# A change to a kernel

A Trainium2 kernel in raw Bass for eight cores. Each change is traced through the code before it is run; then its result is given, and at the end why.

## The inputs

The reference program's inputs, by name, type and shape, before any split over the cores:

~~~text
x: float32 [2, 128, 256]
ctx_1024: float32 [2, 2048, 128]
L0_xattn_Wq: float32 [256, 2048]
L0_xattn_Wk: float32 [128, 2048]
L0_xattn_Wv: float32 [128, 2048]
L0_xattn_Wo: float32 [2048, 256]
L0_xattn_gq: float32 [128]
L0_xattn_gk: float32 [128]
L0_attn_w_in: float32 [256, 768]
L0_attn_b_in: float32 [768]
L0_attn_w_out: float32 [256, 256]
L0_attn_b_out: float32 [256]
L0_ffn_w1: float32 [1024, 256]
L0_ffn_b1: float32 [1024]
L0_ffn_ln_g: float32 [1024]
L0_ffn_ln_b: float32 [1024]
L0_ffn_w2: float32 [256, 1024]
L0_ffn_b2: float32 [256]
L1_xattn_Wq: float32 [256, 256]
L1_xattn_bq: float32 [256]
L1_xattn_Wk: float32 [128, 256]
L1_xattn_bk: float32 [256]
L1_xattn_Wv: float32 [128, 256]
L1_xattn_bv: float32 [256]
L1_xattn_Wkv_dca: float32 [128, 512]
L1_xattn_bkv_dca: float32 [512]
L1_xattn_qn_w: float32 [16]
L1_xattn_qn_b: float32 [16]
L1_xattn_kn_w: float32 [16]
L1_xattn_kn_b: float32 [16]
L1_xattn_kn_dca_w: float32 [16]
L1_xattn_kn_dca_b: float32 [16]
L1_xattn_Wo: float32 [256, 256]
L1_xattn_bo: float32 [256]
L1_attn_qkv: float32 [256, 768]
L1_attn_o_proj: float32 [256, 256]
L1_attn_gamma: float32 [256]
L1_attn_beta: float32 [256]
L1_ffn_router_w: float32 [16, 256]
L1_ffn_expert_bias: float32 [16]
L1_ffn_gate_proj: float32 [16, 256, 224]
L1_ffn_up_proj: float32 [16, 256, 224]
L1_ffn_down_proj: float32 [16, 224, 256]
~~~

## The kernel

This version passes the check below. Parts that the changes do not touch are left out, as marked.

~~~python
from contextlib import ExitStack
import numpy as np
import concourse.bass as bass
from concourse import mybir
F32 = mybir.dt.float32
F32R = mybir.dt.float32r
BF16 = mybir.dt.bfloat16
ALU = mybir.AluOpType
ACT = mybir.ActivationFunctionType
AX = mybir.AxisListType
P = 128
EPS = 1e-5
def build(nc, a, out):
    B, S, D = a["x"].shape
    KV = a["ctx_1024"].shape[1]
    C = a["ctx_1024"].shape[2]
    H = 16
    HD0 = a["L0_xattn_gq"].shape[0]
    NC = KV // P
    KC = D // P
# ... lines 21 to 25 left out
    with ctx:
# ... lines 27 to 30 left out
        ps = ctx.enter_context(nc.psum_tensor("ps", [P, 8, 512], F32))
        ident = sb("ident", [P, P])
        ones = sb("ones", [P, P])
# ... lines 34 to 89 left out
        HD = D // H
        QUAD_ROWS = 32
# ... lines 92 to 106 left out
        SA_VW = HD + 2
# ... lines 108 to 153 left out
        TILE = P // HD
        KBLOCKS = H // TILE * NC // 4
        TBLOCKS = NC // 4
# ... lines 157 to 173 left out
        xb_khi = [at("xb_khi0", 64 * KB, [P, NC * P], F32R), at("xb_khi1", 32 * KB, [P, NC * P], F32R)]
        xb_k = [at("xb_k0", 72 * KB, [P, NC * P]), at("xb_k1", 112 * KB, [P, NC * P])]
        xb_klo = [at("xb_klo0", 72 * KB, [P, NC * P], F32R), at("xb_klo1", 112 * KB, [P, NC * P], F32R)]
        xb_v = at("xb_v", 44 * KB, [P, NC, HD + H * VW])
        xb_wq = at("xb_wq", 24 * KB, [P, KC, D])
        xb_bq = sb("xb_bq", [P, D])
        xb_vec = sb("xb_vec", [P, 6, HD])
        xb_gain = sb("xb_gain", [P, 2, HD])
# ... lines 182 to 189 left out
        xb_qhi = at("xb_qhi", 80 * KB, [P, 2, 2, S], F32R)
        xb_qlo = at("xb_qlo", 82 * KB, [P, 2, 2, S], F32R)
        pair_mask = sb("pair_mask", [P, 2])
        xb_q = at("xb_q", 104 * KB, [P, D])
        xb_t = at("xb_t", 105 * KB, [P, D])
        xb_qk = at("xb_qk", 106 * KB, [P, D])
# ... lines 196 to 207 left out
        xb_s32 = sb("xb_s32", [P, 4, KC * H])
        xb_d32 = at("xb_d32", 102.5 * KB, [P, 4, H])
        xb_den = sb("xb_den", [P, H])
        def quarter(ap, r):
            return ap.rearrange("p (g r n) -> p g r n", r=4, n=P)[:, :, r, :]
        def v_heads(c):
            return xb_v[:, c:c + 2, HD - 1:HD - 1 + H * VW].rearrange("p c (h d) -> p c h d", d=VW)[:, :, :, 0:HD]
        def heads(ap):
            return ap.rearrange("p (h d) -> p h d", d=HD)
        SCORE_BANKS = (4, 6, 2)
# ... lines 218 to 262 left out
        semaphores = {
# ... lines 264 to 333 left out
            "small_psum": "TensorE: the gains in a row, their largest everywhere, the mean sizes everywhere",
            "wq_quant": "DVE: the scales, then each third of a matrix's rounding",
            "wqT_loaded": "DMA: the first, then the second ternary weights transposed",
            "ff_ss_done": "ACT: the squares of a half of the normed inner stream summed",
            "ff_r_done": "Pool: the factor of the layernorm and 1/RMS of its result, then the stream with the outer bias, then 1/RMS of the second quantisation's rows",
            "ff_q_done": "DVE: the stream rounded, then a half of the inner stream",
            "ff_qT_psum": "TensorE: a part of it transposed",
            "ff_qT_done": "DVE: it clipped, in bf16",
            "ff_h_psum": "TensorE: a half of the inner products",
            "ff_h_done": "DVE: a half scaled, with its bias, then a half times 1 + tanh, twice its silu",
            "ff_silu": "ACT: the tanh of half of it",
            "ff_gelu": "ACT: a half's gelu",
            "ff_lnvar": "DVE: mean and variance of the inner layernorm",
            "ff_lnrstd": "Pool: its 1/deviation",
            "ff_normed": "DVE: a half through the inner layernorm",
            "xb_wkv_loaded": "DMA: the second cross attention's weights of k and v, its gains, q's bias, k's and v's in a row, then its weights of q",
            "xb_d_loaded": "DMA: the last rows, their weights, the output's and the biases of k and v everywhere",
            "xb_w_split": "DVE: the weights of k (centred) and v in high and low parts, then k's bias centred",
            "xb_q_ready": "DVE: q's gains times k's and the shift of the scores, then Wq and bq centred",
            "xb_bk_psum": "TensorE: k's bias in a column",
            "xb_bk_done": "ACT: it in SBUF, the bank is read",
            "xb_k_psum": "TensorE: a block of centred k, transposed",
            "xb_k_sq": "ACT: its squares",
            "xb_k_kept": "ACT: the block with its bias in SBUF, its bank is read",
            "xb_k_var": "TensorE: the means of four blocks' squares over the heads, a block in each quadrant",
            "xb_k_dev": "ACT: the deviations of four blocks, the bank is read",
            "xb_k_rstd": "DVE: their reciprocals, then the low part of them with a block's in its own columns",
            "xb_rk_done": "ACT: a block's reciprocals in its own columns, then the high part of all four",
            "xb_k_spread": "TensorE: four blocks' reciprocals at a quarter of their keys, in all rows of the heads",
            "xb_k_norm": "DVE: those quarters of the blocks times them, the bank is read",
            "xb_k_high": "ACT, for the last four DVE: their high part",
            "xb_k_low": "Pool, for the last four DVE: their low part, in place of the blocks",
            "xb_v_psum": "TensorE: two chunks of v",
            "xb_v_done": "ACT: them in SBUF, the bank is read",
            "xb_const": "Pool: the constants around v, then the order of the experts",
            "xb_q_psum": "TensorE: q, centred",
            "xb_q_sq": "ACT: its squares",
            "xb_q_ss": "DVE: their sums",
            "xb_q_sqrt": "ACT: the deviations",
            "xb_q_done": "DVE: q with its gains, for the last rows",
            "xb_qk_done": "DVE: q times k's gains",
            "xb_qT_psum": "TensorE: it transposed, eight heads in a bank's quarter",
            "xb_qT_high": "DVE: eight heads' high part, even and odd heads apart",
            "xb_qT_low": "DVE: their low part",
            "xb_s_psum": "TensorE: four heads' scores with two chunks",
            "xb_p_done": "ACT: their exponentials, the banks are read",
            "xb_pv_done": "TensorE: their sums, xb_p is read",
            "xb_oh_done": "DVE: four heads' sums in SBUF, the bank is read",
            "xb_ohT_psum": "TensorE: them transposed",
            "xb_o_done": "DVE: four heads divided (their bank is read), or half of the heads added to the last rows' part",
            "xb_oT_psum": "TensorE: half of the heads transposed",
            "xb_oT_done": "DVE: them in SBUF",
            "xb_last_psum": "TensorE: the next step for the last rows, in the bank that holds no sums",
            "xb_last_copied": "DVE: that result (k and q one after the other) in SBUF",
            "xb_kd_ss": "DVE: the last rows' squares of k summed",
            "xb_kd_rstd": "Pool: 1/deviation of their k",
            "xb_kdm_done": "DVE: their k and v masked head by head",
            "xb_sd_centred": "DVE: their scores less the maxima, bank 0 is read",
            "xb_pd_exp": "ACT: the exponentials of those",
            "xb_pd_done": "DVE: their probabilities",
            "xb_od_done": "DVE: their part of the heads with v's bias, bank 1 is read",
            "sb_w_loaded": "DMA: the single-headed attention's weights",
            "sb_w_psum": "TensorE: Wq, Wk or Wv of it transposed, then Wq times Wk transposed, then Wv times Wo",
            "sb_w_done": "ACT: that in SBUF, its bank is read",
            "sb_vo_done": "DVE: the single head\'s product of v and o in SBUF",
            "sb_rstd_done": "Pool: the factor of its two norms",
            "sb_psum": "TensorE: its next product",
            "sb_act": "ACT: its next result",
            "sb_dve": "DVE: its next result",
# ... lines 403 to 418 left out
        M = {name: sem(name) for name in semaphores}
        block = ctx.enter_context(nc.Block())
        @block.sync
        def _(sp):
            def load_context(first, last, loaded):
                sp.dma_start(ctx_nat[:, first:last, 0:C],
                             a["ctx_1024"][0].rearrange("(p c) d -> p c d", c=NC)[:, first:last, :]).then_inc(M[loaded], 16)
# ... lines 426 to 455 left out
            sp.dma_start(xb_bq[:, :], a["L1_xattn_bq"].rearrange("(o n) -> o n", o=1).to_broadcast([P, D])).then_inc(M["xb_wkv_loaded"], 16)
# ... lines 457 to 459 left out
            for j in range(KC):
                for q in range(P // QUAD_ROWS):
                    first = q % 2 * 2 * QUAD_ROWS + j * QUAD_ROWS
                    sp.dma_start(w_out[first:first + QUAD_ROWS, q // 2, :],
                                 a["L0_attn_w_out"][j * P + q * QUAD_ROWS:j * P + (q + 1) * QUAD_ROWS, :]).then_inc(M["sa_w_loaded"], 16)
# ... lines 465 to 503 left out
            sp.wait_ge(M["xb_k_psum"], KBLOCKS)
# ... lines 505 to 512 left out
            sp.wait_ge(M["sb_w_psum"], 1)
            for j, name in enumerate(("L1_attn_gamma", "L1_attn_beta")):
                sp.dma_start(sb_g[:, j, :], a[name].rearrange("(o n) -> o n", o=1).to_broadcast([P, D])).then_inc(M["sb_w_loaded"], 16)
            sp.wait_ge(M["xb_q_psum"], 1)
            sp.wait_ge(M["sb_w_psum"], 5)
# ... lines 518 to 526 left out
        def _(pool):
            links = [0]
            def chained(ins):
                links[0] += 1
                ins.then_inc(M["pool_chain"], 1)
                pool.wait_ge(M["pool_chain"], links[0])
            pool.memset(neg_half[:, :], -0.5).then_inc(M["const_made"], 1)
            pool.memset(ones[:, :], 1.0).then_inc(M["const_made"], 1)
# ... lines 535 to 541 left out
            for q in range(P // R):
                pool.tensor_copy(mo_sum[q * R:(q + 1) * R, :], ident[q * R:(q + 1) * R, q * R:(q + 1) * R]).then_inc(M["const_made"], 1)
# ... lines 544 to 572 left out
            for g in range(TBLOCKS):
                rows = head_rows[g * QUAD_ROWS:(g + 1) * QUAD_ROWS, :]
# ... lines 575 to 591 left out
            def k_low(b):
                r = b % 4
                pool.wait_ge(M["xb_k_high"], b + 1)
                pool.tensor_tensor(quarter(xb_klo[b // 4][:, :], r), quarter(xb_k[b // 4][:, :], r), quarter(xb_khi[b // 4][:, :], r).bitcast(F32), ALU.subtract).then_inc(M["xb_k_low"], 1)
# ... lines 596 to 623 left out
        def _(act):
            def xnT_copy(k):
                act.wait_ge(M["xT_psum"], k + 1)
                act.activation(xnT[:, :, :], ps[:, (5, 0, 6)[k], 0:KC * B * S].rearrange("p (k s) -> p k s", k=KC), ACT.Copy).then_inc(M["xnT_ready"], 1)
            def context_high(j):
                act.wait_ge(M["ctxT_psum"], j + 1)
                act.activation(ctxT_hi[:, 4 * j:4 * j + 4, :], ps[:, CTX_BANKS[j], :], ACT.Copy).then_inc(M["ctxT_hi_done"], 1)
            def query_part(c):
# ... lines 632 to 638 left out
                elif c < 6:
                    for j in (2 * (c - 4), 2 * (c - 4) + 1):
                        act.wait_ge(M["wkT_psum"], j + 1)
                        act.activation(wkT[:, G * j:G * j + G, :], ps[:, 4 + j, :], ACT.Copy).then_inc(M["wkT_done"], 1)
                elif c < 8:
                    if c == 6:
                        act.wait_ge(M["gains_done"], 1)
                    for j in (2 * (c - 6), 2 * (c - 6) + 1):
                        act.wait_ge(M["qT_psum"], j + 1)
                        act.activation(qT[:, G * j:G * j + G, :], ps[:, 4 + j % 2, :], ACT.Copy, scale=gqk[:, 0:1]).then_inc(M["qT_done"], 1)
                elif c < 12:
# ... lines 650 to 653 left out
                    act.activation(q3_hi[:, 0, G * j:G * j + G, :], ps[:, 6 + j % 2, :].rearrange("p (h s) -> p h s", h=G),
                                   ACT.Copy).then_inc(M["q3_hi_done"], 1)
# ... lines 656 to 665 left out
            def weights_high(g):
                r = slice(g * 512, (g + 1) * 512)
                act.wait_ge(M[("wk_loaded", "wk2_loaded", "sa_w_loaded", "sa_w_loaded")[g]], 16)
                act.activation(wk_hi[:, r], wk[:, r], ACT.Copy).then_inc(M["q_squared"], 1)
# ... lines 670 to 693 left out
            for j, kind in O_STEPS:
                if kind == "oT":
                    act.wait_ge(M["oT_psum"], j + 1)
                    act.activation(oT[:, G * j:G * j + G, :], ps[:, j % 2, :], ACT.Copy).then_inc(M["oT_done"], 1)
                elif kind == "aT":
                    act.wait_ge(M["aT_psum"], j + 1)
                    act.activation(aT_hi[:, G * j:G * j + G, :], ps[:, 2 + j % 2, :], ACT.Copy).then_inc(M["aT_done"], 1)
            def k_squares(b):
                act.wait_ge(M["xb_k_kept"], b + 1)
                act.activation(xb_sq[b // 4][:, b % 4, :], xb_k[b // 4][:, b % 4 * 512:b % 4 * 512 + 512], ACT.Square).then_inc(M["xb_k_sq"], 1)
# ... lines 704 to 712 left out
            def k_columns(t):
                act.wait_ge(M["xb_k_rstd"], 2 * t + 1)
                for g in range(TBLOCKS):
                    act.activation(xb_rk[:, g, :], xb_dev[:, :], ACT.Copy, scale=quad_mask[:, g:g + 1]).then_inc(M["xb_rk_done"], 1)
                act.wait_ge(M["xb_rk_done"], 5 * t + TBLOCKS)
                if t > 0:
                    act.wait_ge(M["xb_k_spread"], TBLOCKS)
                act.activation(xb_rk_hi[:, :, :], xb_rk[:, :, :], ACT.Copy).then_inc(M["xb_rk_done"], 1)
            def k_high(b):
                act.wait_ge(M["xb_k_norm"], b + 1)
                act.activation(quarter(xb_khi[b // 4][:, :], b % 4), quarter(xb_k[b // 4][:, :], b % 4), ACT.Copy).then_inc(M["xb_k_high"], 1)
            def values(u):
# ... lines 725 to 727 left out
                act.activation(v_heads(2 * u), ps[:, u % 2, :].rearrange("p (c h d) -> p c h d", c=2, d=HD), ACT.Copy).then_inc(M["xb_v_done"], 1)
            def single_head_copy(n):
                act.wait_ge(M["sb_w_psum"], n + 1)
                act.activation((sb_wT + [sb_qk])[n][:, :, :], ps[:, SB_BANKS[n], :].rearrange("p (k d) -> p k d", k=KC), ACT.Copy).then_inc(M["sb_w_done"], 1)
            act.wait_ge(M["xb_bk_psum"], 1)
            act.activation(xb_bkT[:, :], ps[:, 5, 0:2], ACT.Copy).then_inc(M["xb_bk_done"], 1)
# ... lines 734 to 745 left out
            for q in range(4):
# ... lines 747 to 751 left out
                if q == 0:
                    act.wait_ge(M["sa_v_psum"], 1)
                    act.activation(sa_v[:, 0:H * SA_VW].rearrange("p (h d) -> p h d", d=SA_VW)[:, :, 0:HD], ps[:, 1, 0:D].rearrange("p (h d) -> p h d", h=H), ACT.Copy).then_inc(M["sa_v_done"], 1)
# ... lines 755 to 760 left out
            act.activation(sa_oT[:, :, :], ps[:, 5, 0:D].rearrange("p (k s) -> p k s", k=KC), ACT.Copy).then_inc(M["sa_oT_done"], 1)
            k_keep(7)
            for b in range(TBLOCKS, KBLOCKS):
# ... lines 764 to 769 left out
            halves = [slice(t * HALF, (t + 1) * HALF) for t in range(2)]
# ... lines 771 to 778 left out
            single_head_copy(0)
# ... lines 780 to 783 left out
            values(5)
            k_columns(1)
            values(6)
            values(7)
            act.activation(xb_den[:, 0:1], eps2[:, 0:1], ACT.Sqrt)
            k_high(2)
            single_head_copy(1)
# ... lines 791 to 802 stand in the diff
                if m // 2 >= PBUFS:
                    act.wait_ge(M["xb_pv_done"], m // 2 - PBUFS + 1)
                bank = SCORE_BANKS[m // 2 % 3]
                act.activation(xb_p[m // 2 % PBUFS][:, :, :], ps[:, bank:bank + 2, :], ACT.Exp, bias=xb_shift[:, 0:1]).then_inc(M["xb_p_done"], 1)
                if m == LAST_EXP:
                    act.wait_ge(M["xb_sd_centred"], 1)
                    act.activation(xb_pd[:, :], xb_pd[:, :], ACT.Exp, scale=SC).then_inc(M["xb_pd_exp"], 1)
            act.wait_ge(M["mo_psum"], 1)
            act.activation(mo_rT[:, :, :], ps[:, 2, 0:KC * E].rearrange("p (k e) -> p k e", k=KC), ACT.Copy).then_inc(M["mo_act"], 1)
            act.wait_ge(M["sb_psum"], 1)
            act.activation(sb_hT[:, :, :], ps[:, 0, 0:KC * S].rearrange("p (k s) -> p k s", k=KC), ACT.Copy).then_inc(M["sb_act"], 1)
            act.wait_ge(M["sb_psum"], 2)
            act.activation(sb_gT[:, :], ps[:, 1, 0:KC * R], ACT.Copy).then_inc(M["sb_act"], 1)
# ... lines 816 to 818 left out
            act.activation(sb_pT[:, :], ps[:, 5, 0:R], ACT.Copy).then_inc(M["sb_act"], 1)
            act.wait_ge(M["sb_psum"], 5)
            act.activation(sb_oT[:, :, :], ps[:, 6, 0:KC * R].rearrange("p (k r) -> p k r", k=KC), ACT.Copy).then_inc(M["sb_act"], 1)
            act.wait_ge(M["xT_psum"], 4)
            act.activation(mo_xnT[:, :, :], ps[:, 0, 0:KC * R].rearrange("p (k r) -> p k r", k=KC), ACT.Copy).then_inc(M["mo_act"], 1)
# ... lines 824 to 828 left out
            def product_copy(k):
# ... lines 830 to 832 left out
                act.activation(mo_aT[:, k % 2, :, :], ps[0:IP, 1 - k % 2, 0:IC * P].rearrange("p (i n) -> p i n", i=IC), ACT.Copy).then_inc(M["mo_aT_done"], 1)
# ... lines 834 to 840 left out
        def _(dve):
            links = [0]
            def chained(ins):
                links[0] += 1
                ins.then_inc(M["dve_chain"], 1)
                dve.wait_ge(M["dve_chain"], links[0])
            def layernorm(k, rstd_count, rows=P, meanwhile=None):
                for b in range(B):
# ... lines 849 to 851 left out
                    dve.bn_aggr(meanvar[0:rows, b, :], stats[0:rows, b, :]).then_inc(M["ln_var"], 1)
# ... lines 853 to 864 left out
            def context_low(j):
                dve.wait_ge(M["ctxT_hi_done"], j + 1)
                dve.tensor_tensor(ctxT_lo[:, 4 * j:4 * j + 4, :], ps[:, CTX_BANKS[j], :].rearrange("p (c k) -> p c k", c=4),
                                  ctxT_hi[:, 4 * j:4 * j + 4, :].bitcast(F32), ALU.subtract).then_inc(M["ctxT_lo_done"], 1)
            def query_part(c):
# ... lines 870 to 879 left out
                elif 8 <= c < 12:
                    j = c - 8
                    dve.wait_ge(M["q3_hi_done"], j + 1)
                    dve.tensor_tensor(q3_lo[:, 0, G * j:G * j + G, :], ps[:, 6 + j % 2, :].rearrange("p (h s) -> p h s", h=G),
                                      q3_hi[:, 0, G * j:G * j + G, :].bitcast(F32), ALU.subtract).then_inc(M["q3_lo_done"], 1)
# ... lines 885 to 892 left out
            def split_weights(g):
                r = slice(g * 512, (g + 1) * 512)
                dve.wait_ge(M["q_squared"], g + 1)
                dve.tensor_tensor(wk_lo[:, r], wk[:, r], wk_hi[:, r].bitcast(F32), ALU.subtract).then_inc(M["wk_split"], 1)
# ... lines 897 to 953 left out
            def split_output_weights(g):
# ... lines 955 to 957 left out
                dve.tensor_tensor(wo_lo[:, r, :], wo[:, r, :], wo_hi[:, r, :].bitcast(F32), ALU.subtract).then_inc(M["wk_split"], 1)
            def values_low(j):
                dve.wait_ge(M["aT_done"], j + 1)
                dve.tensor_tensor(aT_lo[:, G * j:G * j + G, :], ps[:, 2 + j % 2, :].rearrange("p (h s) -> p h s", h=G),
                                  aT_hi[:, G * j:G * j + G, :].bitcast(F32), ALU.subtract).then_inc(M["q3_lo_done"], 1)
            def per_head(ap, n):
                return ap.unsqueeze(2).to_broadcast([ap.shape[0], n, HD])
# ... lines 965 to 967 left out
            def preparation(step):
# ... lines 969 to 977 left out
                elif step == 3:
                    dve.tensor_tensor(by_head[1], wkv, by_head[0].bitcast(F32), ALU.subtract).then_inc(M["xb_w_split"], 1)
# ... lines 980 to 992 left out
                elif step == 8:
                    for w, means, n in ((xb_wq[:, :, :].rearrange("p k (h d) -> p (k h) d", d=HD), xb_s32[:, 2, 0:KC * H], KC * H),
                                        (heads(xb_bq[:, :]), xb_s32[:, 3, 0:H], H)):
                        dve.tensor_tensor(w, w, per_head(means, n), ALU.subtract).then_inc(M["xb_q_ready"], 1)
            def key_bias():
                bk = xb_bk_row[:, :].rearrange("p (h v d) -> p h v d", v=2, d=HD)[:, :, 0, :]
                head_means(xb_s32[0:1, 0, 0:H], bk, H)
                dve.tensor_tensor(heads(xb_bk_centred[:, :]), bk, per_head(xb_s32[0:1, 0, 0:H], H), ALU.subtract).then_inc(M["xb_w_split"], 1)
# ... lines 1001 to 1003 left out
            def k_reciprocals_low(t):
                dve.wait_ge(M["xb_rk_done"], 5 * (t + 1))
                if t > 0:
                    dve.wait_ge(M["xb_k_spread"], TBLOCKS)
                dve.tensor_tensor(xb_rk_lo[:, :, :], xb_rk[:, :, :], xb_rk_hi[:, :, :].bitcast(F32), ALU.subtract).then_inc(M["xb_k_rstd"], 1)
            def k_normalise(b):
                k = quarter(xb_k[b // 4][:, :], b % 4)
                dve.wait_ge(M["xb_k_spread"], b + 1)
                dve.tensor_tensor(k, k, ps[:, RK_BANKS[b], :].rearrange("p (g n) -> p g n", n=P), ALU.mult).then_inc(M["xb_k_norm"], 1)
# ... lines 1013 to 1078 left out
            def clipped(part, dst, src):
                dve.wait_ge(M["ff_qT_psum"], part)
# ... lines 1081 to 1102 left out
            for r in halves:
                chained(dve.scalar_tensor_tensor(out=ff_h2[:, 0, r], in0=ff_h[:, 0, r], scalar=ff_mv[:, 0, 0:1], in1=lng_all[:, r], op0=ALU.subtract, op1=ALU.mult))
# ... lines 1105 to 1108 left out
            quantise(1, ff_h2, ff_h, halves, lambda: k_normalise(2))
            k_reciprocals_low(1)
            for g in range(2):
                clipped(2 + g, ff_qT2[:, 4 * g:4 * g + 4, :], ps[:, 4 + g, :].rearrange("p (i s) -> p i s", s=S))
            scale_back(1)
            k_normalise(3)
            dve.wait_ge(M["y_psum"], 3)
            dve.scalar_tensor_tensor(out=x_sb[:, 0, :], in0=ps[:, 1, 0:D], scalar=ff_dq[:, 1, :], in1=x_sb[:, 0, :],
                                     op0=ALU.mult, op1=ALU.add).then_inc(M["x_updated"], 1)
# ... lines 1118 to 1133 stand in the diff
                for i in range(2):
                    last = dve.scalar_tensor_tensor(out=xb_qlo[:, t, i, :], in0=q, scalar=pair_mask[:, i:i + 1], in1=xb_qhi[:, t, i, :].bitcast(F32),
                                                    op0=ALU.mult, op1=ALU.subtract)
                last.then_inc(M["xb_qT_low"], 1)
            dve.wait_ge(M["xb_qT_psum"], 1)
            queries(0)
            dve.wait_ge(M["sb_w_psum"], 5)
            dve.tensor_copy(sb_vo[:, :, :], ps[:, SB_BANKS[4], :].rearrange("p (k d) -> p k d", k=KC)).then_inc(M["sb_vo_done"], 1)
            k_normalise(7)
            queries(1)
            def late_key_parts():
                for b in range(TBLOCKS, KBLOCKS):
                    dve.wait_ge(M["xb_k_norm"], b + 1)
                    dve.tensor_copy(quarter(xb_khi[1][:, :], b % 4), quarter(xb_k[1][:, :], b % 4)).then_inc(M["xb_k_high"], 1)
                for b in range(TBLOCKS, KBLOCKS):
                    k = quarter(xb_k[1][:, :], b % 4)
                    dve.wait_ge(M["xb_k_high"], b + 1)
                    dve.tensor_tensor(quarter(xb_klo[1][:, :], b % 4), k, quarter(xb_khi[1][:, :], b % 4).bitcast(F32), ALU.subtract).then_inc(M["xb_k_low"], 1)
            def query_gains():
                chained(dve.tensor_tensor(heads(xb_q[:, :]), heads(xb_q[:, :]), vec(xb_vec, 0), ALU.mult))
                dve.tensor_tensor(heads(xb_q[:, :]), heads(xb_q[:, :]), vec(xb_vec, 1), ALU.add).then_inc(M["xb_q_done"], 1)
            pd = heads(xb_pd[:, :])
            def last_rows(stage):
                if stage == 0:
                    dve.wait_ge(M["xb_last_psum"], 1)
                    dve.tensor_copy(xb_ydT[:, :, :], ps[:, 1, 0:DCA].unsqueeze(1).to_broadcast([P, 8, DCA])).then_inc(M["xb_last_copied"], 1)
                elif stage == 1:
                    dve.wait_ge(M["xb_last_psum"], 2)
                    chained(dve.tensor_tensor(xb_kd[:, :], ps[:, 1, :], xb_bd[:, :], ALU.add))
                    k, k2 = xb_kd[:, 0:D], xb_qk[:, :]
                    head_means(xb_d32[:, 0, :], heads(k), H)
                    chained(dve.tensor_tensor(heads(k), heads(k), per_head(xb_d32[:, 0, :], H), ALU.subtract))
                    chained(dve.tensor_tensor(k2, k, k, ALU.mult))
                    dve.tensor_reduce(xb_d32[:, 1, :], heads(k2), AX.X, ALU.add).then_inc(M["xb_kd_ss"], 1)
                elif stage == 5:
                    dve.wait_ge(M["xb_kd_rstd"], 1)
                    k = heads(xb_kd[:, 0:D])
                    chained(dve.tensor_tensor(k, k, per_head(xb_d32[:, 3, :], H), ALU.mult))
                    chained(dve.tensor_tensor(k, k, vec(xb_vec, 4), ALU.mult))
                    chained(dve.tensor_tensor(k, k, vec(xb_vec, 5), ALU.add))
# ... lines 1174 to 1179 left out
                elif stage == 8:
# ... lines 1181 to 1183 left out
                    dve.tensor_tensor(pd, sd, per_head(xb_d32[:, 0, :], H), ALU.subtract).then_inc(M["xb_sd_centred"], 1)
                elif stage == 10:
# ... lines 1186 to 1188 left out
                    dve.tensor_tensor(pd, pd, per_head(xb_d32[:, 2, :], H), ALU.mult).then_inc(M["xb_pd_done"], 1)
# ... lines 1190 to 1200 left out
            def outputs(n):
                dve.wait_ge(M["xb_ohT_psum"], n // 2 + 1)
                o = ps[:, n // 2, n % 2 * S:(n % 2 + 1) * S].rearrange("p (h d) -> p h d", h=QUAD)
                chained(dve.reciprocal(xb_den[:, n * QUAD:(n + 1) * QUAD], o[:, :, 2 * HD - 1]))
                dve.tensor_tensor(heads(xb_t[:, n * QUAD * HD:(n + 1) * QUAD * HD]), o[:, :, HD - 1:2 * HD - 1],
                                  per_head(xb_den[:, n * QUAD:(n + 1) * QUAD], QUAD), ALU.mult).then_inc(M["xb_o_done"], 1)
            def joined(kc):
                r = slice(kc * P, (kc + 1) * P)
                dve.wait_ge(M["xb_od_done"], 1)
                dve.wait_ge(M["xb_o_done"], (2, 5)[kc])
# ... lines 1211 to 1220 stand in the diff
            outputs(0)
            outputs(1)
            for stage in (10, 11, 12):
                last_rows(stage)
            joined(0)
            sums_copy(1)
# ... lines 1227 to 1232 left out
            def single_head_input():
                dve.wait_ge(M["ln_var"], 5 * B)
                dve.wait_ge(M["sb_w_loaded"], 64)
                chained(dve.scalar_tensor_tensor(out=sb_h[:, :], in0=x_sb[:, 0, :], scalar=meanvar[:, 0, 0:1], in1=sb_g[:, 0, :], op0=ALU.subtract, op1=ALU.mult))
# ... lines 1237 to 1255 left out
            dve.tensor_scalar(mo_s[:, :], mo_s[:, :], mo_m[:, 0:1], None, ALU.subtract).then_inc(M["mo_centred"], 1)
# ... lines 1257 to 1282 left out
        def _(pe):
# ... lines 1284 to 1340 left out
            def gains_part(c):
                if c == 10:
                    pe.wait_ge(M["gains_done"], 1)
                    pe.transpose(ps[0:1, 7, 0:P], gqk[:, :], ident[:, :]).then_inc(M["small_psum"], 1)
                elif c == 11:
                    pe.wait_ge(M["gains_done"], 2)
                    pe.matmul(ps[:, 7, 0:1], ones[0:1, :], gain_max[:, :], start=True, stop=True).then_inc(M["small_psum"], 1)
# ... lines 1348 to 1350 left out
            def scores(i):
# ... lines 1352 to 1361 left out
                for t in range(2):
                    c = b * NC + 2 * c2 + t
                    bank = score_bank(i) + t
# ... lines 1365 to 1397 left out
            def weight_sizes():
                pe.wait_ge(M["wabs_done"], 2 * SIZE_PARTS)
                pe.wait_ge(M["q3_lo_done"], NG)
                pe.matmul(ps[:, 7, 0:2 * SIZE_PARTS], ones[:, :], w_abs[:, :], start=True, stop=True).then_inc(M["small_psum"], 1)
            def weighted_sums(i):
# ... lines 1403 to 1409 left out
                for t in range(2):
                    c = b * NC + 2 * c2 + t
                    for h in range(G):
                        at = ps[:, 4 + 2 * (j % 2) + h // 2, (h % 2) * (C + 2):(h % 2) * (C + 2) + C + 1]
                        first = c2 == 0 and t == 0
# ... lines 1415 to 1472 left out
            def k_variances(t):
                pe.wait_ge(M["xb_k_sq"], TBLOCKS * (t + 1))
# ... lines 1475 to 1483 left out
            def k_spread(b):
                pe.wait_ge(M["mask_ready"], 3)
                pe.wait_ge(M["xb_k_rstd"], 2 * (b // 4 + 1))
                if b == 0:
                    pe.wait_ge(M["xb_k_kept"], 6)
                elif b == 1:
                    pe.wait_ge(M["sa_o_done"], 2)
                elif b == 2:
                    pe.wait_ge(M["x_updated"], 2)
                elif b == 3:
                    pe.wait_ge(M["xb_k_kept"], 5)
                elif b < 6:
                    pe.wait_ge(M["ff_qT_done"], 3)
                elif b == 6:
                    pe.wait_ge(M["xb_k_norm"], TBLOCKS + 1)
                else:
                    pe.wait_ge(M["xb_v_done"], VBLOCKS)
                for part in (xb_rk_hi, xb_rk_lo):
                    last = pe.matmul(ps[:, RK_BANKS[b], :], head_spread[:, b % 4 * P:(b % 4 + 1) * P], part[:, :, :],
                                     start=(part is xb_rk_hi), stop=(part is xb_rk_lo))
                last.then_inc(M["xb_k_spread"], 1)
# ... lines 1505 to 1532 left out
            for j in range(KC):
                pe.wait_ge(M["sa_qkT"], j + 1)
                pe.wait_ge(M["sa_km_done"], j + 1)
                for q in range(4):
                    rows = slice(q * QUAD_ROWS, (q + 1) * QUAD_ROWS)
# ... lines 1538 to 1542 left out
            pe.matmul(ps[:, 1, 0:D], ones[0:1, :], b_v_row[:, :], start=False, stop=True).then_inc(M["sa_v_psum"], 1)
# ... lines 1544 to 1552 left out
            for g in range(4):
                pe.wait_ge(M["sa_pT_done"], g + 1)
                for t in range(4):
                    first = (8 * (t // 2) + 2 * g + t % 2) * SA_VW
# ... lines 1557 to 1570 left out
            k_spread(0)
# ... lines 1572 to 1575 left out
            for b in range(1, TBLOCKS):
                k_spread(b)
# ... lines 1578 to 1580 left out
            pe.wait_ge(M["xb_k_kept"], KBLOCKS)
            pe.wait_ge(M["ff_q_done"], 1)
            for kc in range(KC):
                last = pe.transpose(ps[:, 2, kc * P:(kc + 1) * P], ff_q1[:, 0, kc * P:(kc + 1) * P], ident[:, :])
# ... lines 1585 to 1592 left out
                last.then_inc(M["ff_h_psum"], 1)
            def single_head_transpose(n):
                if n == 0:
                    pe.wait_ge(M["sb_w_loaded"], 32)
                else:
                    pe.wait_ge(M["sb_w_done"], n)
                for j in range(KC):
                    for kc in range(KC):
                        last = pe.transpose(ps[:, SB_BANKS[n], j * D + kc * P:j * D + (kc + 1) * P], sb_w[:, kc, n * D + j * P:n * D + (j + 1) * P], ident[:, :])
                last.then_inc(M["sb_w_psum"], 1)
            def single_head_product(n):
                pe.wait_ge(M["sb_w_done"], 2 + n)
                left, right = ((sb_wT[0], sb_wT[1]), (sb_wT[2], sb_wo))[n]
                for i in range(KC):
                    for j in range(KC):
                        last = pe.matmul(ps[:, SB_BANKS[3 + n], i * D:(i + 1) * D], left[:, j, i * P:(i + 1) * P], right[:, j, :], start=(j == 0), stop=(j == KC - 1))
                last.then_inc(M["sb_w_psum"], 1)
            for u in range(2, VBLOCKS):
                v_block(u)
                if u == 3:
                    single_head_transpose(0)
            single_head_transpose(1)
            pe.wait_ge(M["ff_h_done"], 2)
            warm_up(3, 4)
            for g in range(2):
                pe.wait_ge(M["ff_q_done"], 2 + g)
                for t in range(4):
                    last = pe.transpose(ps[:, 4 + g, t * P:(t + 1) * P], ff_h[:, 0, (4 * g + t) * P:(4 * g + t + 1) * P], ident[:, :])
                last.then_inc(M["ff_qT_psum"], 1)
            pe.wait_ge(M["xb_v_done"], VBLOCKS)
            pe.wait_ge(M["wqT_loaded"], 32)
            for ic in range(FC):
                if ic % 4 == 0:
                    pe.wait_ge(M["ff_qT_done"], 2 + ic // 4)
                last = pe.matmul(ps[:, 1, 0:D], ff_qT2[:, ic, :], w2qT[:, :, ic, :], start=(ic == 0), stop=(ic == FC - 1))
            last.then_inc(M["y_psum"], 1)
            k_spread(4)
            k_spread(5)
            single_head_transpose(2)
            pe.wait_ge(M["xb_k_norm"], 2)
# ... lines 1633 to 1641 stand in the diff
            last.then_inc(M["xb_q_psum"], 1)
            k_spread(6)
            k_spread(7)
# ... lines 1645 to 1651 stand in the diff
                if b == 0:
                    pe.wait_ge(M["xb_k_high"], TBLOCKS)
                    pe.wait_ge(M["xb_k_low"], TBLOCKS)
                    pe.wait_ge(M["sb_w_done"], 4)
                    pe.wait_ge(M["xb_k_norm"], KBLOCKS - 1)
                    pe.wait_ge(M["xb_qT_high"], 1)
                if b == 1:
                    pe.wait_ge(M["sb_vo_done"], 1)
                if b == NC // 2:
# ... lines 1661 to 1679 stand in the diff
                    pe.wait_ge(M["xb_const"], 2)
                    pe.wait_ge(M["xb_k_norm"], KBLOCKS)
                elif first == 0:
                    pe.wait_ge(M["xb_sd_centred"], 1)
                def chunk(i, c):
                    for q in range(QUAD):
                        h = (2 * t + i) * QUAD + q
                        last = pe.matmul(ps[32 * q:32 * q + 32, t, i * S:(i + 1) * S], xb_v[0:P - 1, c, h * VW:h * VW + 2 * HD],
                                         xb_p[(2 * b + i) % PBUFS][0:P - 1, q // 2, (c % 2 * 2 + q % 2) * S:(c % 2 * 2 + q % 2 + 1) * S],
                                         start=(c == 0 and i == 0), stop=(c == NC - 1), skip_group_check=True)
                    if c == first + 1:
                        last.then_inc(M["xb_pv_done"], 1)
                if first == 0:
                    pe.wait_ge(M["xb_p_done"], 2 * b + 2)
# ... lines 1694 to 1696 left out
                else:
                    for i in range(2):
                        pe.wait_ge(M["xb_p_done"], 2 * b + 1 + i)
                        chunk(i, first)
                        chunk(i, first + 1)
            def last_rows(stage):
                if stage == 0:
                    pe.wait_ge(M["xb_d_loaded"], 7 * 16)
                    pe.wait_ge(M["xb_qT_low"], 2)
                    last = pe.transpose(ps[:, 1, 0:DCA], xb_yd[:, :], ident[0:DCA, 0:DCA])
# ... lines 1707 to 1737 left out
            def output_transpose(kc):
                pe.wait_ge(M["xb_o_done"], (3, 6)[kc])
                pe.transpose(ps[:, kc, kc * S:(kc + 1) * S], xb_o[:, kc * P:(kc + 1) * P], ident[:, :]).then_inc(M["xb_oT_psum"], 1)
# ... lines 1741 to 1783 left out
            pe.transpose(ps[:, 5, 0:R], sb_s[:, :], ident[0:R, 0:R]).then_inc(M["sb_psum"], 1)
# ... lines 1785 to 1842 left out
def kernel(**inputs):
# ... lines 1844 to 1847 left out
    B, S, D = x.shape
    share = CORES // B
    rows = S // share
    nc = bacc.Bacc("TRN2", target_bir_lowering=False, num_devices=CORES)
    in_maps = []
    for core in range(CORES):
        b, first = core // share, core % share * rows
# ... lines 1855 to 1865 left out
~~~

## The check

Each version is built for the chip and then run in the instruction-level simulator with its race detector on. The run must end, and the outputs must be finite and agree with the reference within bounds. A version can fail by a data race, a semaphore race, a deadlock, NaN or inf, wrong values, a read of memory that it has not written, or a refusal by the build. The simulator fills memory that was never written with NaN and refuses most reads of bytes that still belong to an earlier tile. The race detector takes semaphore waits and drains, with what follows from them, as order. Queue order serves between TensorE's matmuls and transposes, except in the row-tile case below; on another engine it does not order a compute instruction's write after an earlier compute instruction's read, whatever the distance. It also counts as data races, when nothing orders them, two engines on one PSUM bank and 32-partition quadrant, reads included; two matmuls from different row tiles of one tiling mode into one bank and quadrant; and two Pool instructions in which different Q7 cores both read or both write the same 16 partitions, the cores being counted from each operand's start partition. A wait on an engine's compute instruction covers its earlier compute instructions. Most reads of SBUF or PSUM bytes last written under another tensor's name are refused, padding included.

## Change 1, to the kernel above

~~~diff
--- before.py
+++ after.py
@@ -791,12 +791,12 @@
             k_high(3)
             single_head_copy(2)
             xnT_copy(2)
+            single_head_copy(3)
             act.wait_ge(M["xb_q_psum"], 1)
             act.activation(xb_t[:, :], ps[:, 1, 0:D], ACT.Square).then_inc(M["xb_q_sq"], 1)
             act.wait_ge(M["xb_q_ss"], 1)
             act.activation(xb_s32[:, 2, 0:H], xb_s32[:, 1, 0:H], ACT.Sqrt, scale=1.0 / HD, bias=eps2[:, 0:1]).then_inc(M["xb_q_sqrt"], 1)
             act.activation(xb_den[:, 0:1], eps2[:, 0:1], ACT.Exp)
-            single_head_copy(3)
             act.wait_ge(M["xb_q_ready"], 1)
             for m in range(0, UNITS, 2):
                 act.wait_ge(M["xb_s_psum"], m // 2 + 1)
@@ -1118,16 +1118,18 @@
             layernorm(3, 3, meanwhile=lambda: k_normalise(4))
             k_normalise(5)
             vec = lambda t, j, n=H: t[:, j, :].unsqueeze(1).to_broadcast([P, n, HD])
+            dve.wait_ge(M["xb_q_psum"], 1)
+            chained(dve.tensor_tensor(heads(xb_qk[:, :]), heads(ps[:, 1, 0:D]), vec(xb_gain, 0), ALU.mult))
             dve.wait_ge(M["xb_q_sq"], 1)
             dve.tensor_reduce(xb_s32[:, 1, 0:H], heads(xb_t[:, :]), AX.X, ALU.add).then_inc(M["xb_q_ss"], 1)
             k_normalise(6)
             dve.wait_ge(M["xb_q_sqrt"], 1)
             chained(dve.reciprocal(xb_s32[:, 3, 0:H], xb_s32[:, 2, 0:H]))
+            chained(dve.tensor_tensor(heads(xb_qk[:, :]), heads(xb_qk[:, :]), per_head(xb_s32[:, 3, 0:H], H), ALU.mult))
+            dve.tensor_tensor(heads(xb_qk[:, :]), heads(xb_qk[:, :]), vec(xb_gain, 1), ALU.add).then_inc(M["xb_qk_done"], 1)
             chained(dve.tensor_tensor(heads(xb_q[:, :]), heads(ps[:, 1, 0:D]), per_head(xb_s32[:, 3, 0:H], H), ALU.mult))
-            chained(dve.tensor_tensor(heads(xb_qk[:, :]), heads(xb_q[:, :]), vec(xb_gain, 0), ALU.mult))
-            dve.tensor_tensor(heads(xb_qk[:, :]), heads(xb_qk[:, :]), vec(xb_gain, 1), ALU.add).then_inc(M["xb_qk_done"], 1)
             def queries(t):
-                q = ps[:, 1, t * S:(t + 1) * S]
+                q = ps[:, 1, D + t * S:D + (t + 1) * S]
                 dve.tensor_tensor(xb_qhi[:, t, :, :], q.unsqueeze(1).to_broadcast([P, 2, S]), pair_mask[:, :].unsqueeze(2).to_broadcast([P, 2, S]),
                                   ALU.mult).then_inc(M["xb_qT_high"], 1)
                 dve.wait_ge(M["xb_qT_high"], t + 1)
@@ -1211,10 +1213,10 @@
                 dve.tensor_tensor(xb_o[:, r], xb_o[:, r], xb_t[:, r], ALU.add).then_inc(M["xb_o_done"], 1)
                 dve.wait_ge(M["xb_oT_psum"], kc + 1)
                 dve.tensor_copy(xb_qfT[:, kc, :], ps[:, kc, kc * S:(kc + 1) * S]).then_inc(M["xb_oT_done"], 1)
+            late_key_parts()
             last_rows(0)
+            query_gains()
             last_rows(1)
-            late_key_parts()
-            query_gains()
             for stage in (5, 6, 8):
                 last_rows(stage)
             sums_copy(0)
@@ -1633,9 +1635,9 @@
             single_head_product(0)
             pe.wait_ge(M["x_updated"], 3)
             pe.wait_ge(M["xb_q_ready"], 3)
-            pe.matmul(ps[:, 1, 0:D], ones[0:1, :], xb_bq[0:1, :], start=True, stop=False)
             pe.wait_ge(M["xb_k_norm"], 3)
             xn_transposes(3)
+            pe.matmul(ps[:, 1, 0:D], ones[0:1, :], xb_bq[0:1, :], start=True, stop=False)
             pe.wait_ge(M["xnT_ready"], 3)
             for kc in range(KC):
                 last = pe.matmul(ps[:, 1, 0:D], xnT[:, kc, :], xb_wq[:, kc, :], start=False, stop=(kc == KC - 1))
@@ -1645,7 +1647,7 @@
             single_head_product(1)
             pe.wait_ge(M["xb_qk_done"], 1)
             for t in range(2):
-                last = pe.transpose(ps[:, 1, t * S:(t + 1) * S], xb_qk[:, t * P:(t + 1) * P], ident[:, :])
+                last = pe.transpose(ps[:, 1, D + t * S:D + (t + 1) * S], xb_qk[:, t * P:(t + 1) * P], ident[:, :])
             last.then_inc(M["xb_qT_psum"], 1)
             def scores_t(b):
                 t, first = b // (NC // 2), b % (NC // 2) * 2
@@ -1661,19 +1663,26 @@
                     pe.wait_ge(M["xb_k_high"], KBLOCKS)
                     pe.wait_ge(M["xb_k_low"], KBLOCKS)
                     pe.wait_ge(M["xb_qT_low"], 2)
-                if b >= 1:
+                if b > 1:
                     pe.wait_ge(M["xb_p_done"], 2 * b - 1)
-                for c in (first, first + 1):
-                    for k, q in ((xb_khi, xb_qhi), (xb_klo, xb_qhi), (xb_khi, xb_qlo)):
-                        if b == 0 and c == 0 and q is xb_qlo:
-                            pe.wait_ge(M["xb_qT_low"], 1)
-                        for j in range(4):
-                            rows = slice(j * QUAD_ROWS, (j + 1) * QUAD_ROWS)
-                            bank = SCORE_BANKS[(2 * b + j // 2) % 3] + j % 2
-                            last = pe.matmul(ps[:, bank, c % 2 * 2 * S:(c % 2 + 1) * 2 * S], k[t][rows, c * P:(c + 1) * P], q[rows, t, :, :],
-                                             start=(k is xb_khi and q is xb_qhi), stop=(q is xb_qlo), skip_group_check=True)
-                            if c == first + 1 and q is xb_qlo and j % 2 == 1:
-                                last.then_inc(M["xb_s_psum"], 1)
+                def part(groups):
+                    for c in (first, first + 1):
+                        for k, q in ((xb_khi, xb_qhi), (xb_klo, xb_qhi), (xb_khi, xb_qlo)):
+                            if b == 0 and c == 0 and q is xb_qlo:
+                                pe.wait_ge(M["xb_qT_low"], 1)
+                            for j in groups:
+                                rows = slice(j * QUAD_ROWS, (j + 1) * QUAD_ROWS)
+                                bank = SCORE_BANKS[(2 * b + j // 2) % 3] + j % 2
+                                last = pe.matmul(ps[:, bank, c % 2 * 2 * S:(c % 2 + 1) * 2 * S], k[t][rows, c * P:(c + 1) * P], q[rows, t, :, :],
+                                                 start=(k is xb_khi and q is xb_qhi), stop=(q is xb_qlo), skip_group_check=True)
+                                if c == first + 1 and q is xb_qlo and j % 2 == 1:
+                                    last.then_inc(M["xb_s_psum"], 1)
+                if b == 1:
+                    part((0, 1))
+                    pe.wait_ge(M["xb_p_done"], 1)
+                    part((2, 3))
+                else:
+                    part((0, 1, 2, 3))
             def head_sums(b):
                 t, first = b // (NC // 2), b % (NC // 2) * 2
                 if b == 0:
~~~

### Trace

1. The hunks in order.
 - ACT: `single_head_copy(3)` moves ahead of the wait on `xb_q_psum`. It touches bank `SB_BANKS[3]`, `sb_w_psum` and `sb_w_done`.
 - DVE: a new wait on `xb_q_psum` and a product of `ps[:, 1, 0:D]` with `xb_gain` into `xb_qk`, ahead of the wait on `xb_q_sq`. `xb_qk` is then scaled and shifted, and `xb_q` is read from bank 1 after `xb_qk_done`. `queries` reads bank 1 at `D + t * S`.
 - DVE: `late_key_parts()` goes ahead of `last_rows(0)`, and `query_gains()` goes between `last_rows(0)` and `last_rows(1)`.
 - PE: the bias matmul into bank 1 moves after `xn_transposes(3)`.
 - PE: the transposes of `xb_qk` go to columns `D + t * S` of bank 1.
 - PE: `scores_t` waits on `xb_p_done` from b = 2 on; at b = 1 it runs groups (0, 1), waits for 1, then runs (2, 3).

2. Sizes. `xb_q`, `xb_t` and `xb_qk` stand 1 KiB apart, which fits D = 256 in fp32. `xb_qhi` is `[P, 2, 2, S]` with 2 KiB up to `xb_qlo`, so S = 128. `xb_k` blocks run to 4 × 512 columns in `NC * P`, so NC = 16. With HD = 16, KBLOCKS = 8 and TBLOCKS = 4.

3. ACT's moved copy: can it stall? `single_head_copy(3)` waits for `sb_w_psum` 4. Transposes 0, 1, 2 give 3, and `single_head_product(0)` gives the fourth. That product waits for `sb_w_done` 2, while copies 0 to 2 precede on ACT. It stands before `xn_transposes(3)` on PE, and ACT has already passed `xnT_copy(2)`, so the copy is satisfied without anything later. `single_head_product(1)` needs `sb_w_done` 3, also met. No cycle here.

4. DVE's new read of bank 1. PE closes the product with `last.then_inc(M["xb_q_psum"], 1)`. Two engines now go on from that one increment to read bank 1:
 - ACT: `act.wait_ge(M["xb_q_psum"], 1)`, then `act.activation(xb_t[:, :], ps[:, 1, 0:D], ACT.Square).then_inc(M["xb_q_sq"], 1)`.
 - DVE: `dve.wait_ge(M["xb_q_psum"], 1)`, then `tensor_tensor(heads(xb_qk[:, :]), heads(ps[:, 1, 0:D]), vec(xb_gain, 0), ALU.mult)`.
 Does anything order the two reads? DVE's wait on `xb_q_sq` comes after its read. ACT's next wait, on `xb_q_ss`, comes after its square. ACT's square does not wait for `dve_chain`. No path runs either way. Both cover all 128 partitions of bank 1, hence all four quadrants. The Trainium skill's PSUM page counts ScalarE-read against VectorE-read on one bank and quadrant as a collision, and the check counts reads too. Before the change, DVE's first read of bank 1 followed `xb_q_sqrt`, hence the square. This is a data race.

5. The second read by DVE. `xb_qk_done` is now incremented by the addition into `xb_qk`, and only afterwards comes `tensor_tensor(heads(xb_q[:, :]), heads(ps[:, 1, 0:D]), ...)`. PE waits `pe.wait_ge(M["xb_qk_done"], 1)` and transposes into `ps[:, 1, D + t * S:...]`, columns 256 to 511 of the same bank. The increment covers earlier DVE instructions, not the following one. Other columns do not help, since the bank and quadrants are the same. PE's write and DVE's read are unordered: a second bank conflict.

6. The values of the rearranged arithmetic. `xb_qk` = q·gain·(1/deviation) + shift equals the earlier product in a different order, with only rounding apart. The DVE steps are chained. Each product takes one tensor from PSUM, as VectorE allows. The bank's 512 columns hold D + 2S = 512 exactly.

7. The moved bias matmul. `start=True` still precedes both accumulating matmuls into bank 1, and the x update is waited for by `x_updated` 3. `xnT_copy(2)` reads bank 6, so the new transposes before the bias need not share bank 1; the body of `xn_transposes` is left out. The later transposes clear bits of bank 1, but no accumulation into the q product remains. This closes.

8. `late_key_parts` earlier. It waits for `xb_k_norm` 5 to 8, all from DVE's own earlier `k_normalise` calls, then for its own `xb_k_high`. `xb_k_high` gets four from ACT or earlier and then four from here, so block 4 waits for 5. No wait on `xb_last_psum` precedes it, so `scores_t(8)` is freed sooner. `query_gains` uses only `xb_q` and `xb_vec`. `last_rows(1)` overwrites `xb_qk` after `queries` waited for `xb_qT_psum`, so PE's reads are over.

9. `scores_t(1)`. Groups 0 and 1 use `SCORE_BANKS[2]` = 2, banks 2 and 3; groups 2 and 3 use `SCORE_BANKS[0]` = 4, banks 4 and 5. The first exponential, m = 0, read 4 and 5, and `xb_p_done` 1 covers it. At b = 0 groups use 4, 5, 6 and 7, so banks 2 and 3 hold no unread scores. `SB_BANKS` is left out, but PE waits for `sb_w_done` 4 and `sb_vo_done` 1. Increments of `xb_s_psum` come at j = 1 and j = 3, still two per b. For b = 2 the wait is 3: banks 6 and 7 were read by unit 1 and banks 2 and 3 by unit 2, so that closes. Each of the four row groups has its own bank at any b.

10. Weighing. Step 4's conflict follows from the waits on every schedule and is met first, as soon as q is in bank 1. Step 5's comes later and is of the same kind. No deadlock was found in the moved parts to pre-empt them. The forecast is a data race on PSUM bank 1 between ACT's square and DVE's product with the gain.

Verdict before the run: it fails with a data race (chance of passing: 3 in 100).

### Result

The version failed with a data race.

~~~text
PsumBankConflict: PSUM bank conflict (core 0): Activation READ(ps) and the earlier DVE READ(ps) both use PSUM bank 1, partitions 0-31, and nothing orders them: the earlier instruction is DVE instruction #247 and engine Activation is only synchronized with DVE instructions through #245.
Prior Instruction I-1693 : DVE TensorTensor wait:S[xb_q_psum]>=1 out=[dt.float32@xb_qk_130_set:[[256, 128], [1, 256]]] in=[dt.float32@ps_set+512:[[4096, 128], [1, 256]], dt.float32@xb_gain_set:[[32, 128], [0, 16], [1, 16]]] op=AluOpType.mult  update:S[dve_chain]++1
Current Instruction I-1021 : ACT Activation wait:S[xb_q_psum]>=1 out=[dt.float32@xb_t_129_set:[[256, 128], [1, 256]]] in=[dt.float32@ps_set+512:[[4096, 128], [1, 256]], 0, 1, 0] func=ActivationFunctionType.Square  update:S[xb_q_sq]++1
~~~

## Trying a fix

Step 4 found it: DVE instruction #247, I-1693, is the gain product; ACT's I-1021 is the square, ordered only through #245. DVE must read bank 1 after `xb_q_sq`. Step 5's read of the bank must precede `xb_qk_done`. `late_key_parts` also gets a wait for Pool's `xb_k_low`.

~~~diff
--- before.py
+++ after.py
@@ -1119,14 +1119,13 @@
             k_normalise(5)
             vec = lambda t, j, n=H: t[:, j, :].unsqueeze(1).to_broadcast([P, n, HD])
-            dve.wait_ge(M["xb_q_psum"], 1)
-            chained(dve.tensor_tensor(heads(xb_qk[:, :]), heads(ps[:, 1, 0:D]), vec(xb_gain, 0), ALU.mult))
             dve.wait_ge(M["xb_q_sq"], 1)
             dve.tensor_reduce(xb_s32[:, 1, 0:H], heads(xb_t[:, :]), AX.X, ALU.add).then_inc(M["xb_q_ss"], 1)
+            chained(dve.tensor_tensor(heads(xb_qk[:, :]), heads(ps[:, 1, 0:D]), vec(xb_gain, 0), ALU.mult))
             k_normalise(6)
             dve.wait_ge(M["xb_q_sqrt"], 1)
             chained(dve.reciprocal(xb_s32[:, 3, 0:H], xb_s32[:, 2, 0:H]))
             chained(dve.tensor_tensor(heads(xb_qk[:, :]), heads(xb_qk[:, :]), per_head(xb_s32[:, 3, 0:H], H), ALU.mult))
+            chained(dve.tensor_tensor(heads(xb_q[:, :]), heads(ps[:, 1, 0:D]), per_head(xb_s32[:, 3, 0:H], H), ALU.mult))
             dve.tensor_tensor(heads(xb_qk[:, :]), heads(xb_qk[:, :]), vec(xb_gain, 1), ALU.add).then_inc(M["xb_qk_done"], 1)
-            chained(dve.tensor_tensor(heads(xb_q[:, :]), heads(ps[:, 1, 0:D]), per_head(xb_s32[:, 3, 0:H], H), ALU.mult))
             def queries(t):
                 q = ps[:, 1, D + t * S:D + (t + 1) * S]
@@ -1148,4 +1147,5 @@
                     dve.wait_ge(M["xb_k_norm"], b + 1)
                     dve.tensor_copy(quarter(xb_khi[1][:, :], b % 4), quarter(xb_k[1][:, :], b % 4)).then_inc(M["xb_k_high"], 1)
+                dve.wait_ge(M["xb_k_low"], TBLOCKS)
                 for b in range(TBLOCKS, KBLOCKS):
                     k = quarter(xb_k[1][:, :], b % 4)
~~~

ACT's square now precedes both DVE reads of bank 1, and `xb_qk_done` covers them before PE transposes there. With `late_key_parts` ahead of `last_rows(0)`, no printed wait orders DVE's increments of `xb_k_low` after Pool's four, which PE counts; the new wait does. It could deadlock only if left-out Pool code needed later DVE work before those four, which is unlikely. Left-out bank uses around `scores_t(1)` and bytes under `xb_qk` remain risks. Chance of passing: 80 in 100.

The patched version passed the check.

The patched version passed; it was not run on a chip. It cures both bank conflicts. It gives up the gain product's overlap with ACT's square, and puts `xb_q`'s product back ahead of `xb_qk_done`. "DVE must read bank 1 after `xb_q_sq`" is too strong: ACT's square waiting for DVE's read would order them too. The `xb_k_low` wait guesses at left-out lines; no run tested it alone, nor step 5's reordering.

## Why change 1 failed

The rule comes from the message and the PSUM page of the Trainium skill: two engines on one bank and quadrant conflict unless something orders them, reads included. In the original kernel `xb_q_sqrt` protected these lines: DVE's first read of q in bank 1 stood behind it, hence behind ACT's square. Step 4 calls it DVE's first read of the bank, which is too wide: DVE reads bank 1 earlier, after its wait on `y_psum`, for the stream.

A chip would be harmed when the reads overlap, which one shared release makes likely: that page measured ScalarE-read with VectorE-read raising `PSUM_COLLISION` and mostly returning wrong data.

The trace in hindsight. The forecast was right, and step 4 decided it. Step 5's second conflict, DVE's `xb_q` product from bank 1 against PE's transposes after `xb_qk_done`, follows from the code, but no run reported it; the patched version puts that product before the increment. Step 8 left one question unasked: with `late_key_parts` ahead of `last_rows(0)`, DVE's `xb_k_low` increments might meet PE's wait for `TBLOCKS` meant for Pool's. The patched version waits for Pool's four first; whether left-out waits already ordered them was not run. Steps 7 and 9 left the body of `xn_transposes` and `SB_BANKS` open as unprinted. The pass shows no fault there, but not their contents.

To carry over. When a read of a PSUM bank is moved earlier, onto the semaphore that already releases another engine's read of that bank, check for a wait that orders the two reads: on trn2 two engines' reads of one bank and quadrant collide as well.
